# Moving the two inverse-square-root chains (query/key norms and layer-norm variance) from the vector engine to the Pool engine, with four new signals

A Trainium2 kernel in raw Bass, reviewed for correctness before it was run.

## The reference

~~~python
import numpy as np
import jax
import jax.numpy as jnp
def _softmax(x, axis=-1):
    return jax.nn.softmax(x, axis=axis)
def _gelu(x):
    return jax.nn.gelu(x, approximate=True)
def _silu(x):
    return jax.nn.silu(x)
def _sigmoid(x):
    return jax.nn.sigmoid(x)
def _layernorm(x, axis=-1, eps=1e-05):
    m = jnp.mean(x, axis=axis, keepdims=True)
    v = jnp.var(x, axis=axis, keepdims=True)
    return (x - m) / jnp.sqrt(v + eps)
def _scatter_add(tgt, idx, src, axis=0):
    return tgt.at[idx].add(src)
def _segment_sum(src, seg, n):
    return jax.ops.segment_sum(src, seg, n)
kernel_name = 'mk_prb_d1_jaxref_r8_9fe5c6'
def setup_inputs(seed: int=0):
    np.random.seed(seed)
    _w = jnp.asarray
    def _L0_attn_setup():
        import jax, jax.numpy as jnp
        import numpy as np
        D_MODEL = 128
        N_HEADS = 16
        D_HEAD = D_MODEL // N_HEADS
        BATCH = 2
        SEQ = 256
        def _evolved_attention(x, Wq, bq, Wk, bk, Wv, bv, Wo, bo, Wt, bt, Wg, bg):
            B, S, D = x.shape
            H, dh = (N_HEADS, D_HEAD)
            def heads(y):
                return y.reshape(B, S, H, dh).transpose(0, 2, 1, 3)
            q = heads(x @ Wq + bq)
            k = heads(x @ Wk + bk)
            v = heads(x @ Wv + bv)
            qn = q / jnp.maximum(jnp.linalg.norm(q, axis=-1, keepdims=True), 1e-12)
            kn = k / jnp.maximum(jnp.linalg.norm(k, axis=-1, keepdims=True), 1e-12)
            scores = jnp.einsum('bhqd,bhkd->bhqk', qn, kn)
            temp = jax.nn.sigmoid(x.mean(axis=1) @ Wt + bt) + 0.5
            scores = scores / temp[:, None, None, :]
            kk = max(1, S // 4)
            vals, idx = jax.lax.top_k(scores, kk)
            w = jax.nn.softmax(vals, axis=-1)
            rows = jnp.arange(B * H * S)[:, None]
            attn = jnp.zeros((B * H * S, S), scores.dtype).at[rows, idx.reshape(-1, kk)].set(w.reshape(-1, kk)).reshape(B, H, S, S)
            out = jnp.einsum('bhqk,bhkd->bhqd', attn, v)
            out = out.transpose(0, 2, 1, 3).reshape(B, S, D)
            out = out @ Wo + bo
            gate = jax.nn.sigmoid(x @ Wg + bg)
            return gate * out + (1.0 - gate) * x
        key = jax.random.key(seed)
        ks = jax.random.split(key, 16)
        s = 0.02
        d = D_MODEL
        return {'x': jax.random.normal(ks[0], (BATCH, SEQ, d), jnp.float32), 'Wq': jax.random.normal(ks[1], (d, d), jnp.float32) * s, 'bq': jnp.zeros((d,), jnp.float32), 'Wk': jax.random.normal(ks[2], (d, d), jnp.float32) * s, 'bk': jnp.zeros((d,), jnp.float32), 'Wv': jax.random.normal(ks[3], (d, d), jnp.float32) * s, 'bv': jnp.zeros((d,), jnp.float32), 'Wo': jax.random.normal(ks[4], (d, d), jnp.float32) * s, 'bo': jnp.zeros((d,), jnp.float32), 'Wt': jax.random.normal(ks[5], (d, 1), jnp.float32) * s, 'bt': jnp.zeros((1,), jnp.float32), 'Wg': jax.random.normal(ks[6], (d, d), jnp.float32) * s, 'bg': jnp.zeros((d,), jnp.float32)}
    _L0_attn_in = _L0_attn_setup()
    def _L0_ffn_setup():
        import jax, jax.numpy as jnp
        import numpy as np
        key = jax.random.key(seed)
        kx, kw = jax.random.split(key)
        x = jax.random.normal(kx, (32, 512, 128), dtype=jnp.float32)
        weight = jax.random.normal(kw, (128, 128), dtype=jnp.float32) * 0.01
        return {'x': x, 'weight': weight}
    _L0_ffn_in = _L0_ffn_setup()
    _d = {'L0_attn_x': _L0_attn_in['x'], 'L0_attn_Wq': _L0_attn_in['Wq'], 'L0_attn_bq': _L0_attn_in['bq'], 'L0_attn_Wk': _L0_attn_in['Wk'], 'L0_attn_bk': _L0_attn_in['bk'], 'L0_attn_Wv': _L0_attn_in['Wv'], 'L0_attn_bv': _L0_attn_in['bv'], 'L0_attn_Wo': _L0_attn_in['Wo'], 'L0_attn_bo': _L0_attn_in['bo'], 'L0_attn_Wt': _L0_attn_in['Wt'], 'L0_attn_bt': _L0_attn_in['bt'], 'L0_attn_Wg': _L0_attn_in['Wg'], 'L0_attn_bg': _L0_attn_in['bg'], 'L0_ffn_weight': _L0_ffn_in['weight']}
    _x0 = _d['L0_attn_x']
    _d['L0_attn_x'] = jax.random.normal(jax.random.fold_in(jax.random.key(seed), 1), (32, 256, 128), dtype=_x0.dtype)
    del _x0
    return _d
def reference(L0_attn_x, L0_attn_Wq, L0_attn_bq, L0_attn_Wk, L0_attn_bk, L0_attn_Wv, L0_attn_bv, L0_attn_Wo, L0_attn_bo, L0_attn_Wt, L0_attn_bt, L0_attn_Wg, L0_attn_bg, L0_ffn_weight):
    def _L0_attn_ref(x, Wq, bq, Wk, bk, Wv, bv, Wo, bo, Wt, bt, Wg, bg):
        import jax, jax.numpy as jnp
        import numpy as np
        D_MODEL = 128
        N_HEADS = 16
        D_HEAD = D_MODEL // N_HEADS
        BATCH = 2
        SEQ = 256
        def _evolved_attention(x, Wq, bq, Wk, bk, Wv, bv, Wo, bo, Wt, bt, Wg, bg):
            B, S, D = x.shape
            H, dh = (N_HEADS, D_HEAD)
            def heads(y):
                return y.reshape(B, S, H, dh).transpose(0, 2, 1, 3)
            q = heads(x @ Wq + bq)
            k = heads(x @ Wk + bk)
            v = heads(x @ Wv + bv)
            qn = q / jnp.maximum(jnp.linalg.norm(q, axis=-1, keepdims=True), 1e-12)
            kn = k / jnp.maximum(jnp.linalg.norm(k, axis=-1, keepdims=True), 1e-12)
            scores = jnp.einsum('bhqd,bhkd->bhqk', qn, kn)
            temp = jax.nn.sigmoid(x.mean(axis=1) @ Wt + bt) + 0.5
            scores = scores / temp[:, None, None, :]
            kk = max(1, S // 4)
            vals, idx = jax.lax.top_k(scores, kk)
            w = jax.nn.softmax(vals, axis=-1)
            rows = jnp.arange(B * H * S)[:, None]
            attn = jnp.zeros((B * H * S, S), scores.dtype).at[rows, idx.reshape(-1, kk)].set(w.reshape(-1, kk)).reshape(B, H, S, S)
            out = jnp.einsum('bhqk,bhkd->bhqd', attn, v)
            out = out.transpose(0, 2, 1, 3).reshape(B, S, D)
            out = out @ Wo + bo
            gate = jax.nn.sigmoid(x @ Wg + bg)
            return gate * out + (1.0 - gate) * x
        return _evolved_attention(x, Wq, bq, Wk, bk, Wv, bv, Wo, bo, Wt, bt, Wg, bg)
    def _L0_ffn_ref(x, weight):
        import jax, jax.numpy as jnp
        import numpy as np
        b_weight = jnp.sign(weight)
        return jnp.einsum('bsi,oi->bso', x, b_weight)
    x = L0_attn_x
    xn = _layernorm(x, axis=-1)
    x = x + _L0_attn_ref(xn, L0_attn_Wq, L0_attn_bq, L0_attn_Wk, L0_attn_bk, L0_attn_Wv, L0_attn_bv, L0_attn_Wo, L0_attn_bo, L0_attn_Wt, L0_attn_bt, L0_attn_Wg, L0_attn_bg) + _L0_ffn_ref(xn, L0_ffn_weight)
    return x
_drawn_inputs = setup_inputs
def setup_inputs(seed=0):
    import zlib
    import numpy as np
    out = dict(_drawn_inputs(seed))
    spreads = {'L0_attn_bq': (0.0, 2.0),
     'L0_attn_bk': (0.0, 2.0),
     'L0_attn_bv': (0.0, 0.8),
     'L0_attn_bo': (0.0, 0.8),
     'L0_attn_bg': (0.0, 2.0)}
    factors = {'L0_attn_Wq': 23.027,
     'L0_attn_Wk': 8.0,
     'L0_attn_Wv': 8.0,
     'L0_attn_Wo': 8.0,
     'L0_attn_Wt': 200.0,
     'L0_attn_Wg': 8.0}
    for name, (base, spread) in spreads.items():
        noise = np.random.default_rng([zlib.crc32(name.encode()), seed]).standard_normal(out[name].shape)
        drawn = base * np.exp(spread * noise) if base else spread * noise
        out[name] = jnp.asarray(drawn.astype(out[name].dtype))
    for name, factor in factors.items():
        out[name] = (out[name] * factor).astype(out[name].dtype)
    return out
~~~

## The kernel before

This version passed the check below.

Parts that the change does not touch are left out, as marked.

~~~python
from contextlib import ExitStack
import concourse.bass as bass
from concourse import mybir
P = 128
F32 = mybir.dt.float32
BF16 = mybir.dt.bfloat16
F16 = mybir.dt.float16
I32 = mybir.dt.int32
ALU = mybir.AluOpType
ACT = mybir.ActivationFunctionType
AX = mybir.AxisListType
B, S, D = 32, 256, 128
H, DH = 16, 8
KEEP = S // 4
T = S // P
HH = H // 2
PARTS = 3
STACK = PARTS * PARTS * DH
ROWS = STACK + PARTS
VW = PARTS * DH + 1
EPS_LN = 1e-5
NORM_FLOOR = 1e-12
Q_SCALE = 0.25
TARGET = KEEP - 3.5
SLACK = 7
Z0 = 0.7353
KAPPA = 0.92 / (S * 0.3120)
WIDE_LO, WIDE_HI = 200.0, -200.0
RING_S = 6
RING_V = 7
REMOVED = -4.0
IS_REMOVED = -2.0
RECIPROCAL_BITS = float(0x7EF311C7)
ROOT_BITS = float(0x5F3759DF)
CREDIT = 1
DMA_CREDIT = 16
N_STACK_DMA = 2 * PARTS * PARTS
OFFSET = {"ln": 2, "front": 1, "c0": 0, "c1": -1, "c2": -2, "c3": -3, "f": -4, "back": -5}
SETS = 5
FIRST, LAST = -2, B + 4
STEADY = (5, B - 2)
STEPS = 8
SLOT = {"c0": 0, "c3": 1, "c1": 2, "t": 0, "f": 0, "c2": 1, "v": 2, "x": 2}
TURN = (7, 3)
# ... lines 45 to 73 left out
def build(nc, x, Wq, bq, Wk, bk, Wv, bv, Wo, bo, Wt, bt, Wg, bg, Wf, same_head, head_pick, out):
    ctx = ExitStack()
    with ctx:
        def sb(name, shape, dt=F32):
            return ctx.enter_context(nc.sbuf_tensor(name, shape, dt))
        def psum(name, banks=1):
            return ctx.enter_context(nc.psum_tensor(name, [P, 512 * banks], F32))
        def sem(name):
            return ctx.enter_context(nc.semaphore(name))
# ... lines 83 to 197 left out
        attn_dram = nc.dram_tensor("attn_scratch", (B, P, T * D), F32, kind="Internal").ap()
        s_const, s_ident, s_pset, s_setup, s_wfT, s_wsign = (sem(n) for n in ("s_const", "s_ident", "s_pset", "s_setup", "s_wfT", "s_wsign"))
        front = lambda n=1: (lambda i: n * on("front", i))
        ln = lambda n=1: (lambda i: n * on("ln", i))
        back = lambda n=1: (lambda i: n * on("back", i))
        turns = lambda i: sum(1 for g in TURN if sets_on(i, g))
# ... lines 204 to 208 left out
        C = ("c0", "c1", "c2")
        s_mask = [csig(f"s_mask{j}", (lambda j: lambda i: STEPS * on(C[j], i))(j)) for j in range(3)]
        s_counted = [csig("s_counted0", lambda i: STEPS * on("c0", i), credit=CREDIT),
                     csig("s_counted1", lambda i: STEPS * on("c1", i), credit=CREDIT),
                     csig("s_counted2", lambda i: STEPS * on("c2", i), credit=CREDIT)]
        s_dmask = csig("s_dmask", lambda i: STEPS * on("c3", i))
        s_sel = csig("s_sel", lambda i: 2 * STEPS * on("c3", i))
        s_top = csig("s_top", lambda i: (2 * STEPS - 1) * on("c3", i) + on("c3", prev(i)), credit=CREDIT)
        s_exp = csig("s_exp", lambda i: STEPS * on("f", i))
        s_scale = csig("s_scale", lambda i: on("f", i))
        s_probs = csig("s_probs", lambda i: STEPS * on("f", i))
        s_phi = csig("s_phi", lambda i: STEPS * on("f", i))
        s_plo = csig("s_plo", lambda i: (STEPS - 1) * on("f", i) + on("f", prev(i)), credit=CREDIT)
        s_av = csig("s_av", lambda i: (STEPS - 1) * on("f", i) + on("f", prev(i)))
        s_rden = csig("s_rden", lambda i: on("f", prev(i)) + on("f", i))
        s_attn = csig("s_attn", lambda i: on("f", prev(i)) + on("f", i))
        s_attn_saved = csig("s_attn_saved", back(), 16, DMA_CREDIT)
        half_on = lambda i: any(on(c, i) for c in ("c0", "c1", "c2", "c3"))
        s_cnt = csig("s_cnt", lambda i: 2 * half_on(i), credit=CREDIT)
        s_thr = csig("s_thr", turns)
        s_thrT = csig("s_thrT", turns)
        s_rows = [[csig(f"s_rows{f}_{k}", (lambda g, k: lambda i: k in sets_on(i, g))(TURN[f], k), 16, DMA_CREDIT) for k in range(SETS)]
                  for f in range(2)]
        s_x = csig("s_x", ln(), 16)
        s_xn = csig("s_xn", ln())
        s_shift = csig("s_shift", front())
        s_xnT = csig("s_xnT", front())
        s_xsum = csig("s_xsum", front())
        s_qkvg = csig("s_qkvg", front(2))
        s_sq = csig("s_sq", front())
        s_gexp = csig("s_gexp", front())
        s_base = csig("s_base", front())
        s_tz = csig("s_tz", front())
        s_texp = csig("s_texp", front())
        s_qkn = csig("s_qkn", front(2))
        s_knbf = csig("s_knbf", front())
        s_part0 = csig("s_part0", front(2))
        s_rest = csig("s_rest", front(2))
        s_part1 = csig("s_part1", front())
        s_vp1 = csig("s_vp1", front())
        s_vparts = csig("s_vparts", front())
        s_parts = csig("s_parts", front())
        s_stack = csig("s_stack", front(N_STACK_DMA), 16, DMA_CREDIT)
        s_gram = csig("s_gram", front(2))
        s_mom = csig("s_mom", front(2))
        s_t0 = csig("s_t0", front(2))
        s_escale = csig("s_escale", front())
        s_gate = csig("s_gate", front(2))
        s_aTc = csig("s_aTc", back())
# ... lines 258 to 261 left out
        s_pchain = sem("s_pchain")
        head_bits = mask_a[0][0:1].rearrange("p a t s -> p (a t s)").bitcast(I32)[:, 0:B]
        batch_bits = mask_a[1][0:1].rearrange("p a t s -> p (a t s)").bitcast(I32)[:, 0:B // H]
        flag_sum = rest[0:1, 0:B * H]
        flag_bit = probs[0:1, 0].rearrange("p t s -> p (t s)")[:, 0:B * H]
        head_sum = inv[0:1, 0:B]
        flag_max = inv_t[0:1, 0:B]
        batch_bit = inv_t[0:1, B:2 * B]
        batch_sum = mom2[0:1, 0, 0:B // H]
        x_sems = {n: sem(f"x_{n}") for n in (
# ... lines 272 to 282 left out
        N_CONST = 16
        def wait(eng, c, i, k):
            value = c.at(i, k)
            if not static(value) or value > 0:
                eng.wait_ge(c.sem, value)
        def slot_index(i, g, job):
            k, n = SLOT[job], 0
# ... lines 290 to 296 left out
        def readers(name, i, g):
# ... lines 298 to 305 left out
            if name == "t":
                return [(s_thrT, 1 + (1 if g == TURN[0] and sets_on(i, TURN[1]) else 0))]
            return {1: [(s_xnT, 1)], 2: [(s_qkvg, 2)], 3: [(s_base, 1), (s_tz, 1)], 4: [(s_aTc, 1)],
                    5: [(s_part0, 2), (s_rest, 2), (s_gram, 2)], 6: [(s_mom, 2)], 7: [(s_ytaken, 1)]}[g]
        def wait_free(eng, i, g, job):
            before = []
            for back_by in range(0, 4):
                ii = i - back_by if static(i) else i
                for gg in range(STEPS):
                    for j in jobs(ii, gg):
                        if back_by == 0 and (gg, j) == (g, job):
                            break
                        if SLOT[j] == SLOT[job]:
# ... lines 319 to 322 left out
                if before:
# ... lines 324 to 329 left out
                    return
                if static(i) and ii <= FIRST:
                    return
        def ring(eng, i, off, n):
# ... lines 334 to 377 left out
        def _(sp):
# ... lines 379 to 394 left out
            def rows(i, g):
# ... lines 396 to 399 left out
                for s in (0, 3, 4, 1, 2):
                    if s not in active:
                        continue
                    r = ring(sp, i, (1 if g == TURN[0] else 0) - s, RING_S)
                    wait(sp, s_thrT, i, 1 + (1 if g == TURN[0] and sets_on(i, TURN[1]) else 0))
                    sp.dma_start(q_stack[STACK:ROWS, bass.ds(r * (H * S) + f * HH * S, HH * S)].rearrange("r (h s) -> r h s", h=HH),
                                 thrT[f][s * PARTS * HH:(s + 1) * PARTS * HH, :]).then_inc(s_rows[f][s].sem, 16)
# ... lines 407 to 446 left out
        def _(pe):
# ... lines 448 to 454 left out
            def body(i):
# ... lines 456 to 572 left out
                def turn(g):
                    if "t" not in jobs(i, g):
                        return
                    wait(pe, s_thr, i, 1 + (1 if g == TURN[0] and sets_on(i, TURN[1]) else 0))
                    wait_free(pe, i, g, "t")
                    pt = slot[SLOT["t"]][:, :].bitcast(BF16)
# ... lines 579 to 654 left out
        def _(act):
# ... lines 656 to 658 left out
            def body(i):
# ... lines 660 to 685 left out
                for g in range(STEPS):
                    sign(0, g)
                    if "t" in jobs(i, g):
# ... lines 689 to 691 left out
                        act.copy(thrT[f][:, :], slot[SLOT["t"]][:, :].bitcast(BF16)[0:n, 0:S]).then_inc(s_thrT.sem, 1)
                    if g == 1 and fr:
                        wait_full(act, i, g, "x")
                        act.copy(xnT[:, :], px[:, 0:S]).then_inc(s_xnT.sem, 1)
                    if g == 4 and bk:
                        wait_full(act, i, g, "x")
                        act.copy(attnT[:, :], px[:, 0:S]).then_inc(s_aTc.sem, 1)
                    if g == 5 and fr:
                        wait(act, s_stack, i, 0)
                        wait_full(act, i, g, "x")
                        act.mul(parts[:, 0, 0:S], px[:, 0:S], Q_SCALE).then_inc(s_part0.sem, 1)
                        act.copy(parts[:, 0, S:2 * S], px[:, S:2 * S]).then_inc(s_part0.sem, 1)
                    if on("f", i):
                        wait(act, s_probs, i, g)
                        wait_full(act, i, g, "f")
                        act.activation(expd[:, :, :, :].rearrange("p a t s -> p (a t s)"), slot[SLOT["f"]][:, :], ACT.Exp,
                                       scale=scale_now[:, 0:1]).then_inc(s_exp.sem, 1)
                    if g == 5 and fr:
                        wait(act, s_rest, i, 2)
                        act.copy(parts[:, 1, :], rest[:, :]).then_inc(s_part1.sem, 1)
                    sign(1, g)
                    if g == 2 and fr:
                        wait(act, s_qkvg, i, 2)
                        act.activation(sq[:, :, :], qkvg[:, :, 0:2 * D], ACT.Square).then_inc(s_sq.sem, 1)
                    sign(2, g)
                    copy_counts(g)
                    if on("f", i):
# ... lines 719 to 724 left out
                        act.copy(p_hi[g % 2][:, :, :, :].rearrange("p a t s -> p (a t s)"),
                                 probs[:, :, :, :].rearrange("p a t s -> p (a t s)")).then_inc(s_phi.sem, 1)
                    if g == 2 and fr:
                        act.copy(v_parts[:, bass.ds(r_next, 1), :, :, 0:DH].rearrange("p r t h d -> p (r t) h d"),
                                 qkvg[:, :, 2 * D:3 * D].rearrange("p t (h d) -> p t h d", h=H)).then_inc(s_vp1.sem, 1)
                        act.activation(gate_e[:, :, :], qkvg[:, :, 3 * D:4 * D], ACT.Exp, scale=-1.0).then_inc(s_gexp.sem, 1)
                    if g == 3 and fr:
                        wait(act, s_tz, i, 1)
                        act.activation(temp_w[:, 1:2], temp_w[:, 0:1], ACT.Exp, scale=-1.0).then_inc(s_texp.sem, 1)
# ... lines 734 to 762 left out
        def _(dve):
# ... lines 764 to 766 left out
            dve.wait_ge(s_ident, 1)
            dve.wait_ge(s_pset, 1)
            dve.memset(k_stack[64:ROWS, :], -1.0).then_inc(s_setup, 1)
            dve.wait_ge(s_wsign, 1)
            dve.tensor_tensor(w_ffn[:, :], w_ffn[:, :], ident[:, :], ALU.add)
            dve.tensor_copy(ident_bf[:, :], ident[:, :])
            dve.tensor_scalar(neg_ident[:, :], ident[:, :], -1.0, None, ALU.mult)
            dve.tensor_copy(wt_wide[:, :], wt_col[:, 0:1].broadcast_to([P, P])).then_inc(s_setup, 1)
            def root_op(value, root, work, k):
                if k == 0:
                    return dve.tensor_scalar(root[:, :].bitcast(I32), value[:, :].bitcast(I32), -0.5, ROOT_BITS, ALU.mult, ALU.add)
                if k % 3 == 1:
                    return dve.tensor_tensor(work[:, :], root[:, :], root[:, :], ALU.mult)
                if k % 3 == 2:
                    return dve.scalar_tensor_tensor(out=work[:, :], in0=work[:, :], scalar=-0.5, in1=value[:, :], op0=ALU.mult, op1=ALU.mult)
                return dve.scalar_tensor_tensor(out=root[:, :], in0=work[:, :], scalar=1.5, in1=root[:, :], op0=ALU.add, op1=ALU.mult)
            def body(i):
                fr, bk = on("front", i), on("back", i)
                chain = Chain(dve, s_dchain)
                r_next = ring(dve, i, 1, RING_V) if fr else None
                r_back = ring(dve, i, -5, RING_V) if bk else None
                px = slot[SLOT["x"]]
                def at(r_buf, r):
                    return r_buf[:, bass.ds(r, 1), :, :].rearrange("p r t d -> p (r t) d")
                def root_step(value, root, work, k):
                    chain.wait()
                    chain.add(root_op(value, root, work, k))
                def front_piece(g, pos):
                    if (g, pos) == (0, 3):
                        wait(dve, s_xn, i, 0)
                        dve.tensor_tensor(at(shift_r, r_next), bias_o[:, :, :], xn[:, :, :], ALU.subtract).then_inc(s_shift.sem, 1)
                    if (g, pos) == (1, 3):
                        wait(dve, s_xnT, i, 1)
                        dve.tensor_reduce(xsum[:, :], xnT[:, :], AX.X, ALU.add).then_inc(s_xsum.sem, 1)
                    if (g, pos) == (2, 1):
                        wait_full(dve, i, 2, "x")
                        for t in range(T):
                            dve.tensor_tensor(qkvg[:, t, :], px[:, t * 512:(t + 1) * 512], bias_all[:, :], ALU.add).then_inc(s_qkvg.sem, 1)
                    if (g, pos) == (2, 4):
                        wait(dve, s_sq, i, 1)
                        chain.add(dve.tensor_reduce(norm2[:, :], sq[:, :, :].rearrange("p t (c d) -> p (t c) d", d=DH), AX.X, ALU.add))
                    if (g, pos) == (2, 5):
                        chain.wait()
                        chain.add(dve.tensor_scalar(norm2[:, :], norm2[:, :], NORM_FLOOR ** 2, None, ALU.max))
                    if (g, pos) == (3, 1):
                        wait_full(dve, i, 3, "x")
                        dve.tensor_tensor(at(base_r, r_next), px[:, 0:S].rearrange("p (t d) -> p t d", t=T), x_in[:, :, :],
                                          ALU.add).then_inc(s_base.sem, 1)
                        dve.tensor_scalar(temp_w[:, 0:1], px[:, S:S + 1], 1.0 / S, bias_t[:, 0:1], ALU.mult, ALU.add).then_inc(s_tz.sem, 1)
                    if g == 3 and pos >= 1:
                        root_step(norm2, inv, inv_t, 2 * pos - 2)
                        root_step(norm2, inv, inv_t, 2 * pos - 1)
                    if g == 4 and pos in (0, 1):
                        t = pos
                        chain.wait()
                        dve.tensor_tensor(qkn[:, t, :].rearrange("p (c d h) -> p c h d", c=2, d=DH),
                                          qkvg[:, t, 0:2 * D].rearrange("p (c h d) -> p c h d", c=2, d=DH),
                                          inv[:, t * 2 * H:(t + 1) * 2 * H].rearrange("p (c h a) -> p c h a", c=2, a=1).broadcast_to([P, 2, H, DH]),
                                          ALU.mult).then_inc(s_qkn.sem, 1)
                        if t == 1:
                            wait(dve, s_qkn, i, 2)
                            dve.tensor_copy(kn_bf[:, :, :], qkn[:, :, D:2 * D]).then_inc(s_knbf.sem, 1)
                    if (g, pos) == (4, 0):
                        wait(dve, s_texp, i, 1)
                        chain.add(dve.tensor_scalar(temp_w[:, 2:3], temp_w[:, 1:2], 1.0, None, ALU.add))
                    if (g, pos) == (4, 1):
                        chain.wait()
                        chain.add(dve.reciprocal(temp_w[:, 3:4], temp_w[:, 2:3]))
                    if (g, pos) == (4, 2):
                        chain.wait()
                        chain.add(dve.tensor_scalar(temp_w[:, 4:5], temp_w[:, 3:4], 0.5, Q_SCALE, ALU.add, ALU.mult))
                    if (g, pos) == (4, 3):
                        chain.wait()
                        dve.reciprocal(escale_r[:, bass.ds(r_next, 1)], temp_w[:, 4:5]).then_inc(s_escale.sem, 1)
                    if (g, pos) == (4, 2):
                        wait(dve, s_gexp, i, 1)
                        chain.add(dve.tensor_scalar(gate_e[:, :, :], gate_e[:, :, :], 1.0, None, ALU.add))
                    if (g, pos) in ((4, 5), (5, 5)):
                        chain.wait()
                        dve.reciprocal(at(gate_r, r_next)[:, g - 4, :], gate_e[:, g - 4, :]).then_inc(s_gate.sem, 1)
                    if (g, pos) == (5, 1):
                        wait_full(dve, i, 5, "x")
                        dve.tensor_tensor(gram[:, 0:P], px[:, 512:512 + P], mask_same[:, :], ALU.mult).then_inc(s_gram.sem, 1)
                        dve.tensor_scalar(gram[:, P:P + H], mask_pick[:, :], px[:, 512 + P:512 + P + 1], None, ALU.mult).then_inc(s_gram.sem, 1)
                    if (g, pos) == (5, 2):
                        wait(dve, s_part0, i, 2)
# ... lines 853 to 859 left out
                    if (g, pos) == (6, 0):
                        wait_full(dve, i, 6, "x")
                        y = px[:, 0:2 * S].rearrange("p (t c) -> p t c", t=T)
                        dve.tensor_tensor(prod, y[:, :, 0:D], qkn[:, :, 0:D], ALU.mult).then_inc(s_mom.sem, 1)
                        dve.tensor_scalar(mean[:, :, :], y[:, :, D:D + H], 1.0 / S, None, ALU.mult).then_inc(s_mom.sem, 1)
                    if (g, pos) == (6, 1):
                        wait(dve, s_mom, i, 2)
                        chain.add(dve.tensor_reduce(mom2[:, :, :], prod.rearrange("p t (d h) -> p t h d", d=DH), AX.X, ALU.add))
                        chain.add(dve.tensor_tensor(mean2[:], mean[:], mean[:], ALU.mult))
                    if (g, pos) == (6, 2):
# ... lines 870 to 872 left out
                        chain.wait()
                        chain.add(dve.tensor_scalar(var[:], var[:], 1e-12, None, ALU.max))
                        chain.wait()
                        chain.add(dve.tensor_scalar(dev[:].bitcast(I32), var[:].bitcast(I32), -0.5, ROOT_BITS, ALU.mult, ALU.add))
                    if (g, pos) == (6, 3):
                        chain.wait()
                        chain.add(dve.tensor_tensor(mom2[:], dev[:], dev[:], ALU.mult))
                        chain.wait()
                        chain.add(dve.scalar_tensor_tensor(out=mom2[:], in0=mom2[:], scalar=-0.5, in1=var[:], op0=ALU.mult, op1=ALU.mult))
                        chain.wait()
                        chain.add(dve.scalar_tensor_tensor(out=devz[:], in0=mom2[:], scalar=1.5, in1=dev[:], op0=ALU.add, op1=ALU.mult))
                    if (g, pos) == (6, 4):
                        chain.wait()
                        chain.add(dve.tensor_tensor(dev[:], devz[:], var[:], ALU.mult))
                        wait(dve, s_thr, i, 1 if sets_on(i, TURN[1]) else 0)
                        chain.wait()
                        dve.scalar_tensor_tensor(out=t0_next[:], in0=dev[:], scalar=Z0, in1=mean[:], op0=ALU.mult, op1=ALU.add).then_inc(s_t0.sem, 1)
                        dve.tensor_scalar(step_next[:], dev[:], KAPPA, None, ALU.mult).then_inc(s_t0.sem, 1)
                def norm_piece(g, pos):
                    if g == 5 and pos in (0, 1):
                        if pos == 0:
                            wait(dve, s_x, i, 1)
                        chain.add(dve.bn_stats(bn[:, pos, :], x_in[:, pos, :]))
                    if g == 5 and pos in (2, 3):
                        chain.wait()
                        chain.add(dve.bn_aggr(mv[:, pos - 2, :], bn[:, pos - 2, :]))
                    if (g, pos) == (5, 4):
                        chain.wait()
                        chain.add(dve.tensor_scalar(var_eps[:, :], mv[:, :, 1], EPS_LN, None, ALU.add))
                    if g == 6 and pos >= 1:
                        root_step(var_eps, rstd, rstd_t, 2 * pos - 2)
                        root_step(var_eps, rstd, rstd_t, 2 * pos - 1)
                    if (g, pos) == (7, 5):
                        if fr:
                            wait(dve, s_xnT, i, 1)
                        chain.wait()
                        for t in range(T):
                            ins = dve.tensor_scalar(xn[:, t, :], x_in[:, t, :], mv[:, t, 0:1], rstd[:, t:t + 1], ALU.subtract, ALU.mult)
                        ins.then_inc(s_xn.sem, 1)
                def back_piece(g, pos):
                    if (g, pos) == (7, 1):
                        wait_full(dve, i, 7, "x")
                        dve.tensor_tensor(mix[:, :, :], px[:, 0:S].rearrange("p (t d) -> p t d", t=T), at(shift_r, r_back),
                                          ALU.add).then_inc(s_ytaken.sem, 1)
                    if (g, pos) == (7, 2):
                        wait(dve, s_ytaken, i, 1)
                        chain.add(dve.tensor_tensor(mix[:, :, :], mix[:, :, :], at(gate_r, r_back), ALU.mult))
                    if (g, pos) == (7, 3):
                        chain.wait()
                        wait(dve, s_out, i, 0)
                        dve.tensor_tensor(res[:, :, :], mix[:, :, :], at(base_r, r_back), ALU.add).then_inc(s_res.sem, 1)
                def piece(g, pos):
                    if fr:
                        front_piece(g, pos)
                    if on("ln", i):
                        norm_piece(g, pos)
                    if bk:
                        back_piece(g, pos)
                def largest(ii, gp, hh, k):
                    wait(dve, s_sel, i, k)
                    dve.memset(sel_mark[:, :], 0.0)
                    hp = 2 * (gp % 4) + hh
                    for qt in range(T):
                        ins = dve.max(top8[gp // 4][:, qt, hp, :], p_sel[:, qt * S:(qt + 1) * S])
                    ins.then_inc(s_top.sem, 1)
                for g in range(STEPS):
                    if on("c3", i):
                        wait(dve, s_sel, i, 2 * (g - 1))
                        wait_full(dve, i, g, "c3")
                        dve.tensor_scalar(mask_d[g % 2][:, :, :, :].rearrange("p a t s -> p (a t s)"), slot[SLOT["c3"]][:, :], 0.0, None,
                                          ALU.is_ge).then_inc(s_dmask.sem, 1)
                    piece(g, 0)
# ... lines 945 to 947 left out
                    if on("f", i if g else prev(i)):
                        gp = (g - 1) % STEPS
                        wait(dve, s_phi, i, g)
                        if g > 0 and "v" in jobs(i, g - 1):
                            wait_full(dve, i, g - 1, "v")
                        elif g == 0 and (not static(i) or "v" in jobs(i - 1, 7)):
                            wait(dve, full[SLOT["v"]], i, 0)
                        dve.tensor_tensor(p_lo[gp % 2][:, :, :, :].rearrange("p a t s -> p (a t s)"),
# ... lines 956 to 987 left out
            dve.wait_ge(x_sems["flags"], 1)
            dve.tensor_scalar(flag_sum, p_cnt[0:1, :], 0.0, None, ALU.is_gt).then_inc(x_sems["flagged"], 1)
            dve.wait_ge(x_sems["flagged"], 1)
            dve.tensor_reduce(flag_max, flag_sum.rearrange("p (b h) -> p b h", h=H), AX.X, ALU.max).then_inc(x_sems["flagged"], 1)
            dve.tensor_tensor(flag_bit.rearrange("p (b h) -> p b h", h=H), flag_sum.rearrange("p (b h) -> p b h", h=H),
                              bit_value[:, :].rearrange("p (a h) -> p a h", a=1).broadcast_to([1, B, H]), ALU.mult).then_inc(x_sems["flagged"], 1)
# ... lines 994 to 1010 left out
            def prepare(b):
# ... lines 1012 to 1015 left out
                for t in range(T):
                    link(dve.bn_aggr(mv[:, t, :], bn[:, t, :]))
                link(dve.tensor_scalar(var_eps[:, :], mv[:, :, 1], EPS_LN, None, ALU.add))
                for k in range(10):
# ... lines 1020 to 1050 left out
            def head(h):
# ... lines 1052 to 1058 left out
                for r in range(KEEP // 8):
                    for t in range(T):
                        dve.wait_ge(rounds[t], 2 * r + 1)
                        dve.max(top8[0][:, t, 0, :], probs[:, 0, t, :]).then_inc(rounds[t], 1)
                    for t in range(T):
                        dve.wait_ge(rounds[t], 2 * r + 2)
# ... lines 1065 to 1086 left out
        def _(pool):
# ... lines 1088 to 1108 left out
            def body(i):
                chain = Chain(pool, s_pchain)
                def tt(o, a, b, op, but=0):
                    chain.wait(but)
                    chain.add(pool.tensor_tensor(o, a, b, op))
                def ts(o, a, s1, op, s2=None, op2=None, but=0):
                    chain.wait(but)
                    chain.add(pool.tensor_scalar(o, a, s1, s2, op, op2) if op2 is not None else pool.tensor_scalar(o, a, s1, None, op))
                def ones_like(shape):
                    v = ones_col[:, 0:1]
                    if len(shape) == 3:
# ... lines 1120 to 1135 left out
                def turn(g):
# ... lines 1137 to 1156 left out
                    last, after = (r_1[:, k].rearrange("p n j -> p (n j)") for k in range(2))
                    tt(u_k[:], flat(step_r[f][:]), ones_like([P, n]), ALU.mult)
                    ts(u_e[:], c012, S / 2 - TARGET, ALU.add, but=1)
                    ts(r_left[:], c3, -1.0, ALU.mult, float(KEEP), ALU.add, but=1)
                    ts(u_gt[:], c012, TARGET - S / 2, ALU.is_gt, but=1)
                    tt(r_d[:], eight[:, :].rearrange("p (a j) -> p a j", a=1).broadcast_to([P, rank, 8]),
                       r_left[:, :].rearrange("p (n a) -> p n a", a=1).broadcast_to([P, rank, 8]), ALU.subtract, but=1)
                    ts(u_le[:], c012, TARGET - S / 2, ALU.is_le, but=1)
                    ts(r_w[:, 0], r_d[:], -1.0, ALU.is_equal, but=1)
                    tt(pair(u_d, 0), wide(t3), pair(ends[f], 0), ALU.subtract, but=1)
                    ts(r_w[:, 1], r_d[:], 0.0, ALU.is_equal, but=1)
                    tt(pair(u_d, 1), wide(u_e[:]), pair(ends[f], 1), ALU.subtract, but=1)
                    if on("c3", ii):
# ... lines 1170 to 1178 left out
                    tt(v(r_1), v(r_2)[:, :, 0:1], v(r_2)[:, :, 1:2], ALU.add, but=1)
                    ts(u_w[:].bitcast(I32), u_den[:].bitcast(I32), -1.0, ALU.mult, RECIPROCAL_BITS, ALU.add, but=1)
                    ts(r_z[:], r_left[:], 0.0, ALU.is_equal, but=1)
                    tt(u_b[:], u_den[:], u_w[:], ALU.mult, but=1)
                    tt(r_m[:], last, after, ALU.add, but=1)
                    ts(u_b[:], u_b[:], -1.0, ALU.mult, 2.0, ALU.add, but=1)
                    ts(r_nz[:], r_z[:], -1.0, ALU.mult, 1.0, ALU.add, but=1)
                    tt(u_w[:], u_w[:], u_b[:], ALU.mult, but=1)
                    ts(r_m[:], r_m[:], 0.5, ALU.mult, 0.0, ALU.add, but=1)
                    tt(u_w[:], u_w[:], elo, ALU.mult, but=1)
                    tt(r_x[:], r_m[:], after, ALU.subtract, but=1)
                    tt(u_ti[:], hi, lo, ALU.subtract, but=1)
                    ts(r_x[:], r_x[:], 0.0, ALU.is_le, but=1)
                    tt(u_ti[:], u_ti[:], u_w[:], ALU.mult, but=1)
                    tt(r_x[:], r_x[:], r_nz[:], ALU.mult, but=1)
                    tt(u_ti[:], u_ti[:], lo, ALU.add, but=1)
                    ts(r_y[:], r_left[:], 0.0, ALU.is_lt, but=1)
                    tt(u_tn[:], u_e[:], flat(step_r[f][:]), ALU.mult, but=1)
                    tt(r_x[:], r_x[:], r_y[:], ALU.add, but=1)
                    tt(u_tn[:], u_tn[:], t3, ALU.add, but=1)
                    ts(r_y[:], r_left[:], float(SLACK), ALU.is_gt, but=1)
                    ts(u_b[:], elo, WIDE_LO - 1.0, ALU.is_lt, but=1)
                    tt(bad[:], r_x[:], r_y[:], ALU.add, but=1)
                    ts(u_b2[:], ehi, WIDE_HI + 1.0, ALU.is_gt, but=1)
                    tt(r_m[:], r_m[:], r_nz[:], ALU.mult, but=1)
                    tt(u_b[:], u_b[:], u_b2[:], ALU.mult, but=1)
# ... lines 1205 to 1209 left out
                    tt(u_tn[:], u_ti[:], u_tn[:], ALU.add, but=1)
                    ts(u_in[:], u_in[:], (SLACK / 2) ** 2 + 0.25, ALU.is_gt, but=1)
                    tt(u_tn[:], u_tn[:], t3, ALU.subtract, but=1)
                    tt(u_tn[:], u_tn[:], u_in[:], ALU.mult)
                    tt(ends[f][:, :, 1:3].rearrange("p k c t h -> p k (c t h)"), u_new[:, :, 0:2].rearrange("p k c t h -> p k (c t h)"),
                       ones_like([P, 4, 2 * rank]), ALU.mult, but=1)
                    tt(u_tn[:], u_tn[:], t3, ALU.add, but=1)
                    tt(flat(step_r[f][:, 1:3]), u_k[:, 0:2 * rank], ones_like([P, 2 * rank]), ALU.mult, but=1)
                    tt(flat(thr[f][:, 1:4]), u_tn[:], ones_like([P, n]), ALU.mult, but=1)
                    if on("c3", ii):
                        tt(bad_all[:, bass.ds(done, 1), f * HH:(f + 1) * HH].rearrange("p a h -> p (a h)"), bad[:, 0:HH], bad[:, HH:2 * HH],
                           ALU.add)
                def send(g):
                    if not sets_on(i, g):
                        return
                    f = TURN.index(g)
                    hs = slice(f * HH, (f + 1) * HH)
                    tt(thr[f][:, 0], t0_next[:, :, hs], ones_like([P, T, HH]), ALU.mult)
                    tt(step_r[f][:, 0], step_next[:, :, hs], ones_like([P, T, HH]), ALU.mult)
                    tp = lambda k: thr_parts[:, :, :, k, :].rearrange("p t c h -> p c t h")
                    tt(tp(0), thr[f][:], ones_col[:, 0:1].rearrange("p (a b c) -> p a b c", a=1, b=1).broadcast_to([P, SETS, T, HH]), ALU.mult)
                    tt(thr_rest[:], thr[f][:], tp(0), ALU.subtract)
                    tt(tp(1), thr_rest[:], ones_col[:, 0:1].rearrange("p (a b c) -> p a b c", a=1, b=1).broadcast_to([P, SETS, T, HH]), ALU.mult)
                    chain.wait()
                    pool.tensor_tensor(tp(2), thr_rest[:], tp(1), ALU.subtract).then_inc(s_thr.sem, 1)
                if sets_on(i, TURN[1]):
                    wait(pool, s_thrT, i, 0)
                turn(TURN[1])
                send(TURN[1])
                normalise(1, prev(i), 1)
                if on("front", i):
                    r = ring(pool, i, 1, RING_V)
                    vp = lambda k: v_parts[:, bass.ds(r, 1), :, :, k * DH:(k + 1) * DH].rearrange("p r t h d -> p (r t) h d")
                    vr = v_rest[:, :, :].rearrange("p t (h d) -> p t h d", h=H)
                    wait(pool, s_vp1, i, 1)
                    tt(vr, qkvg[:, :, 2 * D:3 * D].rearrange("p t (h d) -> p t h d", h=H), vp(0), ALU.subtract)
                    tt(vp(1), vr, ones_col[:, 0:1].rearrange("p (a b c) -> p a b c", a=1, b=1).broadcast_to([P, T, H, DH]), ALU.mult)
                    chain.wait()
                    pool.tensor_tensor(vp(2), vr, vp(1), ALU.subtract).then_inc(s_vparts.sem, 1)
                if sets_on(i, TURN[0]):
                    wait(pool, s_thrT, i, 1 if sets_on(i, TURN[1]) else 0)
                turn(TURN[0])
                if on("front", i):
                    wait(pool, s_t0, i, 2)
                send(TURN[0])
                normalise(0, i, on("f", prev(i)) + 1)
                chain.end()
            run(pool, body)
            def end():
                pool.drain()
                pool.wait_ge(s_done, len(s_go))
                pool.sem_clear(s_done)
                for semaphore in x_sems.values():
                    pool.sem_clear(semaphore)
                for semaphore in s_go.values():
                    pool.sem_inc(semaphore, 1)
            end()
            end()
            def prepare(b):
                pass
            def head(h):
                pass
            def finish(b):
                pass
            exact_pass(pool, end, prepare, head, finish)
_INS = ["L0_attn_x", "L0_attn_Wq", "L0_attn_bq", "L0_attn_Wk", "L0_attn_bk", "L0_attn_Wv", "L0_attn_bv", "L0_attn_Wo",
        "L0_attn_bo", "L0_attn_Wt", "L0_attn_bt", "L0_attn_Wg", "L0_attn_bg", "L0_ffn_weight"]
def kernel(**inputs):
    import numpy as _np
    import concourse.bacc as _bacc
# ... lines 1280 to 1283 left out
    for name in _INS:
        a = _np.ascontiguousarray(inputs[name])
        arrays[f"in_{name}"] = a
        args.append(nc.dram_tensor(f"in_{name}", a.shape, _mybir.dt.from_np(a.dtype), kind="ExternalInput").ap())
    head = _np.arange(P) % H
    shapes = {"same_head": (head[:, None] == head[None, :]).astype(_np.float32),
              "head_pick": (head[:, None] == _np.arange(H)[None, :]).astype(_np.float32)}
    for name, a in shapes.items():
        arrays[name] = a
        args.append(nc.dram_tensor(name, a.shape, _mybir.dt.float32, kind="ExternalInput").ap())
    args.append(nc.dram_tensor("out_0", (B, S, D), _mybir.dt.float32, kind="ExternalOutput").ap())
# ... lines 1295 to 1298 left out
~~~

## The change

The vector engine spent ten small dependent instructions per trip on the reciprocal root of the query/key norms, and ten more on the layer-norm variance. The change hands both to Pool. The vector engine signals `s_norm2` and `s_var` when the inputs are ready, and waits on `s_inv` and `s_rstd` just before it uses the results. On Pool the norms keep the bit-pattern seed with three Newton steps, and the variance uses a `pow` seed with one Newton step. The Pool work is placed after each `send`, so that the threshold updates keep their priority.

~~~diff
--- before.py
+++ after.py
@@ -229,8 +229,12 @@
         s_thrT = csig("s_thrT", turns)
         s_rows = [[csig(f"s_rows{f}_{k}", (lambda g, k: lambda i: k in sets_on(i, g))(TURN[f], k), 16, DMA_CREDIT) for k in range(SETS)]
                   for f in range(2)]
         s_x = csig("s_x", ln(), 16)
+        s_var = csig("s_var", ln())
+        s_rstd = csig("s_rstd", ln())
+        s_norm2 = csig("s_norm2", front())
+        s_inv = csig("s_inv", front())
         s_xn = csig("s_xn", ln())
         s_shift = csig("s_shift", front())
         s_xnT = csig("s_xnT", front())
         s_xsum = csig("s_xsum", front())
@@ -787,11 +791,8 @@
                 r_back = ring(dve, i, -5, RING_V) if bk else None
                 px = slot[SLOT["x"]]
                 def at(r_buf, r):
                     return r_buf[:, bass.ds(r, 1), :, :].rearrange("p r t d -> p (r t) d")
-                def root_step(value, root, work, k):
-                    chain.wait()
-                    chain.add(root_op(value, root, work, k))
                 def front_piece(g, pos):
                     if (g, pos) == (0, 3):
                         wait(dve, s_xn, i, 0)
                         dve.tensor_tensor(at(shift_r, r_next), bias_o[:, :, :], xn[:, :, :], ALU.subtract).then_inc(s_shift.sem, 1)
@@ -806,20 +807,17 @@
                         wait(dve, s_sq, i, 1)
                         chain.add(dve.tensor_reduce(norm2[:, :], sq[:, :, :].rearrange("p t (c d) -> p (t c) d", d=DH), AX.X, ALU.add))
                     if (g, pos) == (2, 5):
                         chain.wait()
-                        chain.add(dve.tensor_scalar(norm2[:, :], norm2[:, :], NORM_FLOOR ** 2, None, ALU.max))
+                        dve.tensor_scalar(norm2[:, :], norm2[:, :], NORM_FLOOR ** 2, None, ALU.max).then_inc(s_norm2.sem, 1)
                     if (g, pos) == (3, 1):
                         wait_full(dve, i, 3, "x")
                         dve.tensor_tensor(at(base_r, r_next), px[:, 0:S].rearrange("p (t d) -> p t d", t=T), x_in[:, :, :],
                                           ALU.add).then_inc(s_base.sem, 1)
                         dve.tensor_scalar(temp_w[:, 0:1], px[:, S:S + 1], 1.0 / S, bias_t[:, 0:1], ALU.mult, ALU.add).then_inc(s_tz.sem, 1)
-                    if g == 3 and pos >= 1:
-                        root_step(norm2, inv, inv_t, 2 * pos - 2)
-                        root_step(norm2, inv, inv_t, 2 * pos - 1)
                     if g == 4 and pos in (0, 1):
                         t = pos
-                        chain.wait()
+                        wait(dve, s_inv, i, 1)
                         dve.tensor_tensor(qkn[:, t, :].rearrange("p (c d h) -> p c h d", c=2, d=DH),
                                           qkvg[:, t, 0:2 * D].rearrange("p (c h d) -> p c h d", c=2, d=DH),
                                           inv[:, t * 2 * H:(t + 1) * 2 * H].rearrange("p (c h a) -> p c h a", c=2, a=1).broadcast_to([P, 2, H, DH]),
                                           ALU.mult).then_inc(s_qkn.sem, 1)
@@ -897,16 +895,14 @@
                         chain.wait()
                         chain.add(dve.bn_aggr(mv[:, pos - 2, :], bn[:, pos - 2, :]))
                     if (g, pos) == (5, 4):
                         chain.wait()
-                        chain.add(dve.tensor_scalar(var_eps[:, :], mv[:, :, 1], EPS_LN, None, ALU.add))
-                    if g == 6 and pos >= 1:
-                        root_step(var_eps, rstd, rstd_t, 2 * pos - 2)
-                        root_step(var_eps, rstd, rstd_t, 2 * pos - 1)
+                        dve.tensor_scalar(var_eps[:, :], mv[:, :, 1], EPS_LN, None, ALU.add).then_inc(s_var.sem, 1)
                     if (g, pos) == (7, 5):
                         if fr:
                             wait(dve, s_xnT, i, 1)
                         chain.wait()
+                        wait(dve, s_rstd, i, 1)
                         for t in range(T):
                             ins = dve.tensor_scalar(xn[:, t, :], x_in[:, t, :], mv[:, t, 0:1], rstd[:, t:t + 1], ALU.subtract, ALU.mult)
                         ins.then_inc(s_xn.sem, 1)
                 def back_piece(g, pos):
@@ -1235,8 +1231,20 @@
                 if sets_on(i, TURN[1]):
                     wait(pool, s_thrT, i, 0)
                 turn(TURN[1])
                 send(TURN[1])
+                if on("front", i):
+                    wait(pool, s_norm2, i, 1)
+                    tt(inv_t[:, :], norm2[:, :], ones_like([P, T * 2 * H]), ALU.mult)
+                    ts(inv[:, :].bitcast(I32), inv_t[:, :].bitcast(I32), -0.5, ALU.mult, ROOT_BITS, ALU.add)
+                    for k in range(3):
+                        tt(inv_t[:, :], inv[:, :], inv[:, :], ALU.mult)
+                        tt(inv_t[:, :], inv_t[:, :], norm2[:, :], ALU.mult)
+                        ts(inv_t[:, :], inv_t[:, :], -0.5, ALU.mult, 1.5, ALU.add)
+                        if k < 2:
+                            tt(inv[:, :], inv[:, :], inv_t[:, :], ALU.mult)
+                    chain.wait()
+                    pool.tensor_tensor(inv[:, :], inv[:, :], inv_t[:, :], ALU.mult).then_inc(s_inv.sem, 1)
                 normalise(1, prev(i), 1)
                 if on("front", i):
                     r = ring(pool, i, 1, RING_V)
                     vp = lambda k: v_parts[:, bass.ds(r, 1), :, :, k * DH:(k + 1) * DH].rearrange("p r t h d -> p (r t) h d")
@@ -1251,8 +1259,16 @@
                 turn(TURN[0])
                 if on("front", i):
                     wait(pool, s_t0, i, 2)
                 send(TURN[0])
+                if on("ln", i):
+                    wait(pool, s_var, i, 1)
+                    tt(rstd[:, :], var_eps[:, :], neg_half[:, 0:T], ALU.pow)
+                    tt(rstd_t[:, :], rstd[:, :], rstd[:, :], ALU.mult)
+                    tt(rstd_t[:, :], rstd_t[:, :], var_eps[:, :], ALU.mult)
+                    ts(rstd_t[:, :], rstd_t[:, :], -0.5, ALU.mult, 1.5, ALU.add)
+                    chain.wait()
+                    pool.tensor_tensor(rstd[:, :], rstd[:, :], rstd_t[:, :], ALU.mult).then_inc(s_rstd.sem, 1)
                 normalise(0, i, on("f", prev(i)) + 1)
                 chain.end()
             run(pool, body)
             def end():
~~~

## The check

The check is the build for the chip, then a run in the instruction-level simulator with its race detector on. The run must end, and the outputs must be finite and agree with the reference within bounds. The ways it can end:

A. it passes
B. a data race: two accesses to the same memory (SBUF, PSUM or DRAM) that nothing orders, a PSUM bank conflict among them
C. a semaphore race: a wait that different increments can meet, or an increment or clear that is not ordered with a wait and can change what the wait sees
D. deadlock or hang: instructions wait on each other for ever, whether the build finds the cycle, the simulator stops, or the run times out
E. NaN or inf turns up in an output or on the way
F. wrong values: finite, but they differ from the reference by more than the check allows
G. a read of memory that was never written or still holds another tile's data, or an access out of bounds
H. the build refuses the kernel: no space, an operand or instruction that the hardware rules do not allow, or a check of the builder such as low-precision accumulation
I. the chip stops the program with an error

## The review, before the run

**Deadlock, the first risk.** Four new cross-engine edges appear.

- Pool waits `s_norm2`, which DVE raises at (2,5). The wait stands after `send(TURN[1])`, so the step-3 thresholds leave before Pool blocks.
- DVE waits `s_inv` at (4,0). Pool must by then have finished `turn(3)` and `send(3)`. PE already waits `s_thr` for its step-3 transpose, and with c3 on, DVE's step-4 `wait_full(dve, i, g, "c3")` follows that. So `turn(3)` already had to finish without DVE's step 4. Its half-1 counts are finished by the end of the previous trip, and its half-1 top values at step 0 of this one.
- Pool waits `s_var`, raised at (5,4). Where the front is on, Pool has just waited `s_t0`, raised later at (6,4), so this adds nothing. On trip -2 only layer norm runs, and nothing precedes it on Pool.
- DVE waits `s_rstd` at (7,5). Pool reaches it after `turn(7)`, `send(7)` and `s_t0`. All of these need at most DVE (6,4) and half-0 counts from steps 0 to 3.

`normalise(1, prev(i), 1)` now also waits for DVE (2,5). A cycle would need something before (2,5) to wait for that half's `s_attn`. Half-1 accumulation resumes only after step 4, so this looks closed, although the accumulator code is not shown.

**Counts.** `s_norm2` and `s_inv` are `front()`, one per trip. `s_var` and `s_rstd` are `ln()`, one per trip. Each has one raising instruction under the same `on(...)` condition, and each wait asks for 1. The second `s_inv` wait at (4,1) is already met. Each signal has one producing engine, so no other increment can satisfy a wait.

**Buffers.**

- `norm2`: DVE writes it, and Pool reads it after `s_norm2`. DVE's next write is in the next trip, after it has waited `s_inv`. Pool's last instruction follows `chain.wait()`, so `s_inv` covers all earlier Pool reads.
- `inv`: DVE reads it at (4,0) and (4,1), then waits `s_qkn` 2. Pool rewrites it only after the next `s_norm2`, which DVE issues later.
- `inv_t`: only Pool uses it in the loop. The later aliases `flag_max` and `batch_bit` follow DVE's `s_inv` wait on trip 30.
- `var_eps`: DVE's rewrite comes after it has waited `s_rstd`.
- `rstd`: DVE reads it at (7,5). The next trip's (0,3) waits `s_xn`, ahead of the next `s_var`. The front is on at i+1 whenever layer norm is on at i.
- - `qkvg` read at (4,0): it does not depend on the removed `chain.wait()`. The path is `s_qkvg`, ACT, `s_sq`, DVE (2,4).

**Removed chain steps.** (2,5) and (5,4) each keep a `chain.wait()` before their instruction. The front pieces at step 6 no longer have root steps between them. Trip 30 already ran the front without layer norm, so they do not depend on those steps. The `mv` reads at (7,5) are covered by the wait at (5,4).

**Numerics.** The norm loop computes y·(1.5 − 0.5·x·y²) three times, with the last multiply peeled out to carry `s_inv`. That matches `root_op` for k = 0 to 9. Pool already uses the int32-view `tensor_scalar` for `RECIPROCAL_BITS`. The variance path seeds with x^-0.5 and refines once. `var_eps` is positive because of `EPS_LN`.

**Shapes.** `inv` is sliced as two blocks of 2·H, so it is 64 wide, which is `T * 2 * H`. `rstd` is indexed by t and has T columns.

**Least trusted.** `neg_half[:, 0:T]` with `ALU.pow`. The diff neither allocates nor fills `neg_half`, so it must sit in the omitted allocation and Pool setup lines, as `ones_col` and `eight` do. The slice suggests an existing wider constant. If it were absent, or `pow` refused on Pool, the build would fail. No new SBUF is claimed. Four more semaphores should fit the 256 that the Trainium skill's main page gives per core, of which some are reserved.

Chances: A 79%, B 4%, C 2%, D 5%, E 1%, F 2%, G 1%, H 6%, I 0%.

Forecast: A

## The result

The version passed the check.

## Which parts matter

Each of these was run through the same check:

- the change without its part at lines 1239 to 1255 (from `normalise(1, prev(i), 1)`) of the kernel before: deadlocked ("DeadlockException: Deadlock detected! / simulate(): machine quiescent with 28 timeline(s) still parked — deadlock: /   core 0 I-10517: parked on SemWait { wait: SyncWait { sync_type: semaphore, id: 142, ant_name: Some("s_rstd"), wait_mode: sem_ge_imm, wait_value: Some(1), wait_reg: None }, receive_overhead_ns: 7 }")

## Why

**The new waits are real and have one raiser each.** `s_rstd` and `s_inv` are raised only by the last instruction of the two new Pool blocks. The run without lines 1239 to 1255 lacks both blocks and deadlocks, with an instruction parked on `s_rstd` for the value 1.

The waiter is DVE's `wait(dve, s_rstd, i, 1)` at (7,5), and with the blocks gone nothing raises that signal. By `OFFSET`, trip -2 has layer norm on and the front off. DVE's first `s_rstd` wait therefore comes on trip -2 and its first `s_inv` wait on trip -1, which fits `s_rstd` being the signal printed.

**Where the norm block stands on Pool.** Pool's code order is `send(TURN[1])`, the wait on `s_norm2`, the raise of `s_inv`, `turn(TURN[0])`, the wait on `s_t0`. DVE's order is the raise of `s_norm2` at (2,5), the wait on `s_inv` at (4,0), the raise of `s_t0` at (6,4). Each of these two Pool waits is for something DVE raises before it would need Pool's answer.

Had the norm block stood after `wait(pool, s_t0, i, 2)`, Pool would wait for DVE's (6,4) while DVE stood at (4,0) waiting for Pool. That closes a cycle on the first front trip (not run).

**Where the variance block stands.** DVE raises `s_var` at (5,4), ahead of `s_t0` at (6,4), and where the front is on Pool waits for `s_t0` first. DVE needs `s_rstd` only at (7,5). Putting this block under `on("front", i)` instead of `on("ln", i)` would leave trip -2 with a waiter and no raiser (not run).

**Reuse of the buffers.**
- `norm2`, `inv`, `inv_t`: the raising multiply follows `chain.wait()`, so `s_inv` covers every earlier Pool read. DVE rewrites `norm2` at (2,4) of the next trip, after its own `s_inv` wait. Pool rewrites `inv` only after the next `s_norm2`. DVE issues that after `wait(dve, s_qkn, i, 2)` has shown both reads of `inv` finished.
- `var_eps`, `rstd`: DVE rewrites `var_eps` after waiting for `s_rstd`. It reads `rstd` at (7,5) and waits for `s_xn` at (0,3) of the next trip, ahead of the next `s_var`.

Raising `s_norm2` on the reduce at (2,4) would let Pool read `norm2` while the floor at (2,5) rewrites it, which is a race (not run).

**Order inside Pool.** Every new step but the last of each block goes through `tt` or `ts` with `but=0`, and the last follows a `chain.wait()` of its own, so each waits for all earlier chained work. Copying the `but=1` of the neighbouring code would leave the immediately preceding result unordered, since each step after a block's first reads it (not run).

**Numbers.** The seed is followed by twelve instructions, four per Newton step, where `root_op` used nine, three per step, for k = 1 to 9. The factor -0.5 now comes after the multiply by `norm2`; barring underflow, scaling by a power of two does not change the rounding. The last multiply is outside the `k < 2` branch and carries the signal. The variance path uses a `pow` seed and one refinement, and the check accepted its result.

**What the evidence does not settle.** The two Pool blocks were left out together, so no run shows either alone. The effect of the norm block on `normalise(1, prev(i), 1)`, which now starts later, rests on left-out accumulator lines; only the passing run closes it. The error margin is not shown.

## On a chip

The pass does not show how accurate Pool's `pow` is on silicon, nor whether one Newton step is enough there; nothing shown states its error, so this rests on the code alone. Whether moving the work to Pool saves any time is also open, since no timing is shown.

## The review in hindsight

The forecast was right. The deciding step was to set the two code orders side by side: Pool's `s_norm2` wait after `send(TURN[1])` against DVE's `s_inv` wait at (4,0), and `s_var` at (5,4) against `s_t0` at (6,4). The review also singled out trip -2, where only layer norm runs. That is where the first `s_rstd` wait falls, and the run without the Pool blocks parked on that signal.

Its least trusted place, `neg_half` with `ALU.pow` on Pool, was settled by the pass: the constant exists and the build accepts the operation. The doubt about `normalise(1, prev(i), 1)` was stated as resting on lines not shown, which was fair. No real flaw was found.

## What to carry to other kernels

When a dependent chain moves to another engine, each result handed back becomes a wait that only the new block can satisfy; with the Pool blocks left out, this kernel deadlocked on `s_rstd`. Check that raiser and waiter share the same trip condition, first trips included. Then write both engines' orders side by side, and see that the new block stands ahead of any wait its consumer can satisfy only later. Put the finishing signal on the chain's last instruction, so that it also covers the reads of the input buffers.
